# Token rows for the expert sort: from PE transposes with ACT/DVE re-splitting to DMA transposes of the fp16 state tiles

A Trainium2 kernel in raw Bass, reviewed for correctness before it was run.

## The reference

~~~python
import numpy as np
import jax
import jax.numpy as jnp
def _softmax(x, axis=-1):
    return jax.nn.softmax(x, axis=axis)
def _gelu(x):
    return jax.nn.gelu(x, approximate=True)
def _silu(x):
    return jax.nn.silu(x)
def _sigmoid(x):
    return jax.nn.sigmoid(x)
def _layernorm(x, axis=-1, eps=1e-05):
    m = jnp.mean(x, axis=axis, keepdims=True)
    v = jnp.var(x, axis=axis, keepdims=True)
    return (x - m) / jnp.sqrt(v + eps)
def _scatter_add(tgt, idx, src, axis=0):
    return tgt.at[idx].add(src)
def _segment_sum(src, seg, n):
    return jax.ops.segment_sum(src, seg, n)
kernel_name = 'mk_adaln_ffn_d1_seqx_r4_41576d'
def setup_inputs(seed: int=0):
    np.random.seed(seed)
    _w = jnp.asarray
    def _rec_inputs():
        import jax
        import jax.numpy as jnp
        _rk = jax.random.key(seed)
        x = -7.109e-05 + 0.9999 * jax.random.normal(jax.random.fold_in(_rk, 1), (2, 1024, 256), jnp.float32)
        _lenS = 1024 - jax.random.randint(jax.random.fold_in(_rk, 7), (2,), 0, max(1, 1024 // 4) + 1, jnp.int32)
        _lenS2 = 1024 - jax.random.randint(jax.random.fold_in(_rk, 8), (2,), 0, max(1, 1024 // 4) + 1, jnp.int32)
        cond_1024 = -0.00356592 + 0.997978 * jax.random.normal(jax.random.fold_in(_rk, 11), (2, 256), jnp.float32)
        return (x, cond_1024)
    x, cond_1024 = _rec_inputs()
    def _L0_cond_setup():
        import jax, jax.numpy as jnp
        import numpy as np
        N, T, D, H = (128, 128, 256, 256)
        key = jax.random.key(seed)
        k1, k2, k3, k4 = jax.random.split(key, 4)
        x = jax.random.normal(k1, (N, T, D), dtype=jnp.float32)
        h0 = jax.random.normal(k2, (N, H), dtype=jnp.float32)
        Wx = jax.random.normal(k3, (D, H), dtype=jnp.float32) / np.sqrt(D)
        Wh = jax.random.normal(k4, (H, H), dtype=jnp.float32) / np.sqrt(H)
        b = jnp.zeros((H,), dtype=jnp.float32)
        return {'x': x, 'h0': h0, 'Wx': Wx, 'Wh': Wh, 'b': b}
    _L0_cond_all = _L0_cond_setup()
    _L0_cond_in = {k: v for k, v in _L0_cond_all.items() if k in ('Wx', 'Wh', 'b')}
    del _L0_cond_all
    def _L0_ffn_setup():
        import jax, jax.numpy as jnp
        import numpy as np
        D_MODEL = 256
        N_EXPERTS = 8
        TOP_K = 2
        HIDDEN = 4 * D_MODEL
        key = jax.random.key(seed)
        ks = jax.random.split(key, 6)
        B, S = (2, 512)
        x = jax.random.normal(ks[0], (B, S, D_MODEL), dtype=jnp.float32)
        shared_w1 = jax.random.normal(ks[1], (HIDDEN, D_MODEL), dtype=jnp.float32) * 0.02
        shared_w2 = jax.random.normal(ks[2], (D_MODEL, HIDDEN), dtype=jnp.float32) * 0.02
        experts_w1 = jax.random.normal(ks[3], (N_EXPERTS, HIDDEN, D_MODEL), dtype=jnp.float32) * 0.02
        experts_w2 = jax.random.normal(ks[4], (N_EXPERTS, D_MODEL, HIDDEN), dtype=jnp.float32) * 0.02
        gate_w = jax.random.normal(ks[5], (N_EXPERTS, D_MODEL), dtype=jnp.float32) * 0.02
        return {'x': x, 'shared_w1': shared_w1, 'shared_w2': shared_w2, 'experts_w1': experts_w1, 'experts_w2': experts_w2, 'gate_w': gate_w}
    _L0_ffn_all = _L0_ffn_setup()
    _L0_ffn_in = {k: v for k, v in _L0_ffn_all.items() if k in ('shared_w1', 'shared_w2', 'experts_w1', 'experts_w2', 'gate_w')}
    del _L0_ffn_all
    return {'x': x, 'cond_1024': cond_1024, 'L0_cond_Wx': _L0_cond_in['Wx'], 'L0_cond_Wh': _L0_cond_in['Wh'], 'L0_cond_b': _L0_cond_in['b'], 'L0_ffn_shared_w1': _L0_ffn_in['shared_w1'], 'L0_ffn_shared_w2': _L0_ffn_in['shared_w2'], 'L0_ffn_experts_w1': _L0_ffn_in['experts_w1'], 'L0_ffn_experts_w2': _L0_ffn_in['experts_w2'], 'L0_ffn_gate_w': _L0_ffn_in['gate_w']}
def reference(x, cond_1024, L0_cond_Wx, L0_cond_Wh, L0_cond_b, L0_ffn_shared_w1, L0_ffn_shared_w2, L0_ffn_experts_w1, L0_ffn_experts_w2, L0_ffn_gate_w):
    import jax
    import jax.numpy as jnp
    def _L0_cond_ref(x, h0, Wx, Wh, b):
        import jax, jax.numpy as jnp
        import numpy as np
        N, T, D, H = (128, 128, 256, 256)
        xp = jnp.einsum('ntd,dh->nth', x, Wx) + b
        def step(prev_h, xp_t):
            next_h = jnp.tanh(xp_t + prev_h @ Wh)
            return (next_h, next_h)
        _, h = jax.lax.scan(step, h0, jnp.swapaxes(xp, 0, 1))
        return jnp.swapaxes(h, 0, 1)
    def _L0_ffn_ref(x, shared_w1, shared_w2, experts_w1, experts_w2, gate_w):
        import jax, jax.numpy as jnp
        import numpy as np
        D_MODEL = 256
        N_EXPERTS = 8
        TOP_K = 2
        HIDDEN = 4 * D_MODEL
        B, S, D = x.shape
        T = B * S
        x_flat = x.reshape(T, D)
        shared = jnp.einsum('td,dh->th', x_flat, shared_w1.T)
        shared = jnp.einsum('th,hd->td', jax.nn.silu(shared), shared_w2.T)
        gate_logits = x_flat @ gate_w.T
        top_k_gates, top_k_idx = jax.lax.top_k(gate_logits, TOP_K)
        top_k_gates = jax.nn.softmax(top_k_gates, axis=1)
        gates = jnp.zeros((T, N_EXPERTS), dtype=x.dtype)
        gates = gates.at[jnp.arange(T)[:, None], top_k_idx].set(top_k_gates)
        h = jnp.einsum('td,ehd->teh', x_flat, experts_w1)
        expert_out = jnp.einsum('teh,edh->ted', jax.nn.silu(h), experts_w2)
        selected = jnp.einsum('ted,te->td', expert_out, gates)
        return (shared + selected).reshape(B, S, D)
    x = x + _L0_ffn_ref(_L0_cond_ref(x, cond_1024, L0_cond_Wx, L0_cond_Wh, L0_cond_b), L0_ffn_shared_w1, L0_ffn_shared_w2, L0_ffn_experts_w1, L0_ffn_experts_w2, L0_ffn_gate_w)
    return x
_drawn_inputs = setup_inputs
def setup_inputs(seed=0):
    import zlib
    import numpy as np
    out = dict(_drawn_inputs(seed))
    spreads = {'L0_cond_b': (0.0, 0.395)}
    factors = {'cond_1024': 8.0}
    for name, (base, spread) in spreads.items():
        noise = np.random.default_rng([zlib.crc32(name.encode()), seed]).standard_normal(out[name].shape)
        drawn = base * np.exp(spread * noise) if base else spread * noise
        out[name] = jnp.asarray(drawn.astype(out[name].dtype))
    for name, factor in factors.items():
        out[name] = (out[name] * factor).astype(out[name].dtype)
    return out
~~~

## The kernel before

This version passed the check below.

Parts that the change does not touch are left out, as marked.

~~~python
from contextlib import ExitStack
import numpy as np
import concourse.bass as bass
from concourse import mybir
F32 = mybir.dt.float32
F16 = mybir.dt.float16
BF16 = mybir.dt.bfloat16
U32 = mybir.dt.uint32
ALU = mybir.AluOpType
ACT = mybir.ActivationFunctionType
AX = mybir.AxisListType
P = 128
B, T, D = 2, 1024, 256
HID = 1024
E = 8
SHARED = 0
TOP = 2
K = D // P
Q = HID // P
NTOK = B * T
C = P // B
L = T // C
COLS = C * B
EXACT_ROUNDS = 2
SPECULATIVE_ROUNDS = 1 + EXACT_ROUNDS
MAX_F16 = 65504.0
TOLERANCE = 2.0 ** -18
EXPECTED_SAME = P * K * (COLS - B)
TILES = NTOK // P
SLOT_TILES = (TOP * NTOK + E * (P - 1)) // P
COMMON_TILES = SLOT_TILES // 4 * 4 + 1
LOOPED = COMMON_TILES // 4 * 4 - 4
ALL_TILES = TILES + SLOT_TILES
META = 4
ROW = D + META
SORT_RING = 8
BANK = 512
BLOCK = 2 * COLS
BLOCKS = NTOK // BLOCK
ARRIVALS = ((0, 1), (1, 2), (2, 4), (4, BLOCKS))
HALVES = HID // BANK
TPB = BANK // P
WCOLS = K * HID + Q * D
MATRIX = WCOLS // 2
CHUNK = BANK
CHUNKS = WCOLS // CHUNK
WIDE = 2 * CHUNK
WIDES = WCOLS // WIDE
FFNS = E + 1
EXPONENT = 14
STATE_SCALE = float(2 ** EXPONENT)
LEAST_MAX = 2.0 ** -40
EXPONENT_MASK = 0x7F800000
SCALE_BITS = float((EXPONENT + 2 * 127) << 23)
UP_UNSCALE = 2.0 ** (-2 * EXPONENT)
HIDDEN_SCALE = 1.0 / D
DOWN_UNSCALE = D * 2.0 ** (-2 * EXPONENT)
RING = 4
SPACE = 2 * K * NTOK + 2 * HID - 512
AHEAD = 2
SORT_FROM = 2
SORT_TILES = TILES // 2
EARLY_WIDES = 6 * WIDES - 2
BOUND_BATCHES = ((0, 2), (2, 3), (3, 4), (4, 5), (5, 6), (6, FFNS))
FOUND_BY_DVE = BOUND_BATCHES[0][1]
WIDE_FINDS_FROM = FOUND_BY_DVE + L // CHUNKS
SPLIT_FROM = 6
LATE_WIDES = BOUND_BATCHES[-1][0] * WIDES
LATE_SPLITS = tuple(range(LATE_WIDES + (3 * n + 1) // 2, LATE_WIDES + (3 * n + 4) // 2) for n in range(TILES - 2 - SPLIT_FROM))
def found_upto(f):
    return (min(f, WIDE_FINDS_FROM) - FOUND_BY_DVE) * CHUNKS + max(f - WIDE_FINDS_FROM, 0) * WIDES
LAST = FFNS - 1
def build(nc, x_cols, x_rows, h0_cols, wx, wh, bias, weights, gate_cols, out):
    ctx = ExitStack()
    with ctx:
        def sb(name, shape, dt=F32):
            return ctx.enter_context(nc.sbuf_tensor(name, shape, dt))
        def sem(name):
            return ctx.enter_context(nc.semaphore(name))
        sorted_rows = nc.dram_tensor("sorted_rows", [SLOT_TILES, P, ROW], F32).ap()
# ... lines 81 to 97 left out
        gate_sb = sb("gate_sb", [P, K, E])
        identity = sb("identity", [P, P])
        before = sb("before", [P, P])
        ones = sb("ones", [P, P])
        pad_row = sb("pad_row", [P, ROW])
        iota_e = sb("iota_e", [P, E])
        iota_full = sb("iota_full", [P, TILES])
# ... lines 105 to 108 left out
        same_count_u = sb("same_count_u", [P, 1], U32)
        x16 = sb("x16", [P, RING, 2, K, P], F16)
        guess = x16[:, 0]
        wh_guess = x16[:, 1].rearrange("p a k n -> p (a k n)").rearrange("p (k n) -> p k n", k=K)
        at = [0]
        def carve(*shape):
            n = int(np.prod(shape))
            v = space[:, at[0]:at[0] + n]
            at[0] += n
            assert at[0] <= SPACE
            if len(shape) == 1:
                return v
            if len(shape) == 2:
                return v.rearrange("p (a b) -> p a b", a=shape[0])
            return v.rearrange("p (a b c) -> p a b c", a=shape[0], b=shape[1])
        hr = carve(SORT_RING, ROW)
        hr16 = hr.rearrange("p u r -> p (u r)").bitcast(F16).rearrange("p (u r) -> p u r", u=SORT_RING)
        after_rows = at[0]
        at[0] = RING * ROW
        onehot = carve(TOP, TILES, E)
        picked = carve(TILES, E)
        earlier = carve(E, TILES)
        per_tile = carve(E, TILES)
        running = carve(E, TILES)
        restart = carve(E, TILES)
        slot_of = carve(E, TILES)
        assert at[0] <= after_rows
        at[0] = after_rows
        ys = carve(RING, D)
        magnitudes = ys[:, 2:4].rearrange("p u d -> p (u d)").bitcast(BF16)
# ... lines 139 to 142 left out
        x_res = carve(2, D)
        slots_u = carve(TILES, TOP).bitcast(U32)
        meta = carve(TILES, META)
        sorted_meta = carve(SLOT_TILES, META)
# ... lines 147 to 155 left out
        drift_ok = hidden[:, n_drift:2 * n_drift].rearrange("p (k n) -> p k n", k=K)
        routing_at = at[0]
        logits = carve(TILES, E)
        best_from = at[0]
        best = carve(TILES, E)
        best_at = carve(TILES, E).bitcast(U32)
        chosen = carve(TOP, TILES)
        gap = carve(TILES)
        half_tanh = carve(TILES)
        masked = space[:, best_from:best_from + TOP * TILES * E].rearrange("p (t e) -> p t e", e=E)
        filled = logits.rearrange("p t e -> p (t e)").rearrange("p (e t) -> p e t", e=E)
        tiles_of = carve(E)
        tiles_upto = carve(E)
        base = carve(E)
        slots = carve(TOP, TILES)
        ended = carve(SLOT_TILES, E)
        is_expert = ended
        differs = space[:, routing_at:routing_at + SLOT_TILES - 1]
        scale_parts = space[:, routing_at:routing_at + SLOT_TILES * E].rearrange("p (t e) -> p t e", e=E)
        Z = [[ctx.enter_context(nc.psum_tensor(f"z{p}{m}", [P, BANK], F32)) for m in range(K)] for p in range(2)]
        PY = [ctx.enter_context(nc.psum_tensor(f"py{u}", [P, BANK], F32)) for u in range(2)]
        ahead = [Z[0], Z[1], PY]
        PX, PX1 = (ctx.enter_context(nc.psum_tensor(f"px{u}", [P, BANK], F32)) for u in range(2))
        row_bank = [PX, PX1]
        wx_in, wh_in, x_in = sem("wx_in"), sem("wh_in"), [sem(f"x_in{n}") for n in range(len(ARRIVALS))]
        bias_in, h0_in, gate_in = sem("bias_in"), sem("h0_in"), sem("gate_in")
        w_in = [sem(f"w_in{f}") for f in range(FFNS)]
        bound_ok, found = sem("bound_ok"), sem("found")
        bound_all_ok, split_ok, high_ok = sem("bound_all_ok"), sem("split_ok"), sem("high_ok")
        x_res_in = [sem(f"x_res_in{u}") for u in range(2)]
        xs_in = [sem(f"xs_in{u}") for u in range(RING)]
        consts = sem("consts")
        identity_ok, pad_ok = sem("identity_ok"), sem("pad_ok")
# ... lines 189 to 197 left out
        x_hi_general, x_lo_general, up_mm_general, logits_general = (
            sem(n) for n in "x_hi_general x_lo_general up_mm_general logits_general".split())
        tiles_ok = sem("tiles_ok")
        logits_mm, gap_ok, tanh_ok, picked_ok, prefix_mm, prefix_read, routed = (
            sem(n) for n in "logits_mm gap_ok tanh_ok picked_ok prefix_mm prefix_read routed".split())
        chain = sem("chain")
        x_hi_ok, x_lo_ok, up_mm, hidden_ok, h_hi_ok, h_lo_ok, down_mm, y_ok = (
            sem(n) for n in "x_hi_ok x_lo_ok up_mm hidden_ok h_hi_ok h_lo_ok down_mm y_ok".split())
        turned = [[sem(f"turned_{part}{p}") for p in range(2)] for part in ("hi", "lo")]
        row_mm, row_hi, row_ok, row_copied = sem("row_mm"), sem("row_hi"), sem("row_ok"), sem("row_copied")
        sorted_ok = [sem(f"sorted_ok{u}") for u in range(SORT_RING)]
        meta_in, idx_ok, idx_step = sem("meta_in"), sem("idx_ok"), sem("idx_step")
        stored = [sem(f"stored{u}") for u in range(RING)]
        added = [sem(f"added{u}") for u in range(RING)]
        padded, padded_out = sem("padded"), sem("padded_out")
        pool_waited, sp_waited, act_waited = sem("pool_waited"), sem("sp_waited"), sem("act_waited")
        block = ctx.enter_context(nc.Block())
        GENERAL_ROUNDS = C - EXACT_ROUNDS
        def outs_of(t):
            return 16 * (t // RING) if t >= RING else None
        def column(k, j):
            return states[:, k, bass.ds(j, 1), :].rearrange("p a n -> p (a n)")
        def weight(f, at, n, part):
            c, start = divmod(at, WIDE)
            return w_split[:, bass.ds(f * (2 * WCOLS) + (2 * c + part) * WIDE + start, n)]
        highs_by_act = [late[0] for late in LATE_SPLITS]
# ... lines 224 to 230 left out
        def _(sp):
            sp.dma_start(wx_sb, wx).then_inc(wx_in, 16)
            for n, (start, end) in enumerate(ARRIVALS):
                columns = slice(start * BLOCK, end * BLOCK)
                sp.dma_start(xT[:, :, columns], x_cols[:, :, columns].rearrange("k p n -> p k n")).then_inc(x_in[n], 16)
                if n == 0:
                    sp.dma_start(bias_sb[:], bias).then_inc(bias_in, 16)
                    sp.dma_start(wh_sb, wh).then_inc(wh_in, 16)
                    sp.dma_start(states[:, :, 0, 0:B], h0_cols).then_inc(h0_in, 16)
            sp.dma_start(gate_sb[:], gate_cols).then_inc(gate_in, 16)
            for f in range(FFNS):
                sp.dma_start(w_slots[:, f * CHUNKS + 2:(f + 1) * CHUNKS + 2].rearrange("p s c -> p (s c)"),
                             weights[f]).then_inc(w_in[f], 16)
            sp.wait_ge(pad_ok, 3)
            sp.dma_start(sorted_rows.rearrange("t p r -> p t r"),
                         pad_row[:].unsqueeze(1).broadcast_to([P, SLOT_TILES, ROW])).then_inc(padded, 16)
            sp.dma_start(out[NTOK:NTOK + P, :], pad_row[:, 0:D]).then_inc(padded_out, 16)
            def tile_of(dram, t):
                return dram[bass.ds(t, 1), :, :].rearrange("a p d -> (a p) d")
            def turn(g, p):
                for part, ready in ((0, h_hi_ok), (1, h_lo_ok)):
                    sp.wait_ge(ready, g * HALVES + HALVES)
                    sp.sem_inc(sp_waited, 1)
                    if part == 0 and not (isinstance(g, int) and g < AHEAD):
                        sp.wait_ge(down_mm, g - 1)
                        sp.sem_inc(sp_waited, 1)
                    sp.dma_start_transpose(hiddenT[:, p, part], hidden_rows[p][:, part]).then_inc(turned[part][p], 16)
            sorted_x = sorted_rows.rearrange("t p r -> (t p) r").bitcast(F16).rearrange("(t p) r -> t p r", p=P)
            def load(t, u):
                sp.wait_ge(up_mm, (t + (TILES - RING + 1)) * HALVES)
                sp.sem_inc(sp_waited, 1)
                sp.dma_start_transpose(x16[:, u].rearrange("p a k n -> p (a k) n"),
                                       sorted_x[bass.ds(t, 1), :, 0:2 * D].rearrange("a p d -> (a p) d")).then_inc(xs_in[u], 16)
            def load_meta(start, tiles):
                sp.dma_start(sorted_meta[:, bass.ds(start, tiles)],
                             sorted_rows[bass.ds(start, tiles), :, D:D + META].rearrange("t p r -> p t r")).then_inc(meta_in, 16)
            for g in range(TILES):
                turn(g, g % 2)
                if g == TILES - 3:
                    for u in range(SORT_RING):
                        sp.wait_ge(sorted_ok[u], 16 * TOP * TILES // SORT_RING)
                    load(0, 0)
                    load(1, 1)
                    load_meta(0, 2 * RING)
                elif g > TILES - 3:
                    load(g - TILES + RING, g - TILES + RING)
            for t in range(RING):
                turn(TILES + t, t % 2)
                load(t + RING, t)
            with sp.Fori(1, LOOPED // RING) as i:
                for u in range(RING):
                    turn(i * RING + (TILES + u), u % 2)
                    load(i * RING + (RING + u), u)
                    if u == 0:
                        sp.wait_ge(idx_ok, i + 1)
                        sp.sem_inc(sp_waited, 1)
                        load_meta(i * RING + RING, RING)
            for t in range(LOOPED, COMMON_TILES):
# ... lines 289 to 291 left out
                if t == LOOPED:
                    sp.wait_ge(idx_ok, LOOPED // RING + 1)
                    load_meta(LOOPED + RING, SLOT_TILES - LOOPED - RING)
            used = sp.value_load(used_u[0:1, 0:1], min_val=1, max_val=SLOT_TILES)
            with sp.If(used > COMMON_TILES):
                for t in range(COMMON_TILES, SLOT_TILES):
                    turn(TILES + t, t % 2)
            for t in range(COMMON_TILES, SLOT_TILES):
                sp.wait_ge(xs_in[t % RING], 16 * (t // RING + 1))
        @block.gpsimd
        def _(pool):
            nc.gpsimd.memset(identity[:], 0.0).then_inc(identity_ok, 1)
            nc.gpsimd.memset(before[:], 1.0).then_inc(identity_ok, 1)
            nc.gpsimd.memset(pad_row[:], 0.0).then_inc(pad_ok, 1)
# ... lines 306 to 319 left out
            nc.gpsimd.iota(pad_row[:, D:D + 1], pattern=[[1, 1]], base=NTOK, channel_multiplier=1,
                           allow_small_or_imprecise_dtypes=True).then_inc(pad_ok, 2)
            def waited(semaphore, value):
                pool.wait_ge(semaphore, value)
                pool.sem_inc(pool_waited, 1)
# ... lines 325 to 332 left out
                                               P, bass.bass_isa.ReduceOp.max).then_inc(bound_all_ok, 1)
            for n in range(len(BOUND_BATCHES) - 1):
                reduce_bounds(n)
            reduce_bounds(len(BOUND_BATCHES) - 1)
            pool.wait_ge(routed, 1)
            pool.wait_ge(padded, 16)
            for t in range(TILES):
                if t >= SORT_RING:
                    pool.wait_ge(row_copied, t - SORT_RING + 1)
                waited(row_ok, t + 1)
                for k in range(TOP):
                    nc.gpsimd.indirect_dma_start(
                        out=sorted_slots, out_offset=bass.IndirectOffsetOnAxis(slots_u[:, t, k:k + 1], 0),
                        in_=hr[:, t % SORT_RING], in_offset=None).then_inc(sorted_ok[t % SORT_RING], 16)
                if RING <= t < TILES - RING:
                    u = t - RING
                    waited(sorted_ok[u], 16 * TOP)
                    nc.gpsimd.tensor_copy(hr[:, u, D:ROW], meta[:, u + SORT_RING]).then_inc(row_copied, 1)
            pool.wait_ge(tiles_ok, 1)
            used = pool.value_load(used_u[0:1, 0:1], min_val=1, max_val=SLOT_TILES)
            def add(t):
                u = t % RING
                waited(idx_ok, t // RING + 1)
                if 1 <= t <= RING:
                    waited(added[(t - 1) % RING], outs_of(t + 3))
                elif t:
                    neighbour = pool.value_load(neighbour_out[0:1, t:t + 1], min_val=16, max_val=outs_of(SLOT_TILES + RING))
                    waited(added[(t - 1) % RING], neighbour)
                if t >= 2:
                    waited(added[(t - 2) % RING], outs_of(t + 2))
                waited(y_ok, t + (TILES + 1))
                nc.gpsimd.indirect_dma_start(
                    out=out, out_offset=bass.IndirectOffsetOnAxis(token_idx[:, t:t + 1], 0),
                    in_=ys[:, u], in_offset=None, compute_op=ALU.add).then_inc(added[u], 16)
            def all_added(end):
                for t in range(end - RING, end):
# ... lines 369 to 380 left out
        def _(dve):
# ... lines 382 to 393 left out
            def next_start(h, count, started):
                for k in range(K):
                    dve.wait_ge(h[k], count)
                nc.vector.tensor_copy(states[:, :, 0, B:COLS], states[:, :, L, 0:COLS - B]).then_inc(started, 1)
            def find_largest(f):
                dve.wait_ge(w_in[f], 16)
# ... lines 400 to 416 left out
            def split(c, high_by_act=False):
# ... lines 418 to 422 left out
                else:
                    link(nc.vector.tensor_scalar(high, whole, scale, None, ALU.mult))
                nc.vector.scalar_tensor_tensor(low, whole, scale, high, ALU.mult, ALU.subtract).then_inc(split_ok, 1)
            def split_upto(end):
                for c in range(split_done[0], end):
# ... lines 428 to 437 left out
            for n in range(1, len(BOUND_BATCHES) - 1):
                find_scales(n)
                split_upto(min(BOUND_BATCHES[n][1] * WIDES, EARLY_WIDES))
            def states_low(g, ready=x_hi_ok, done=x_lo_ok):
                dve.wait_ge(ready, g + 1)
                nc.vector.scalar_tensor_tensor(x16[:, g % RING, 1], states[:, :, g + 1], STATE_SCALE, x16[:, g % RING, 0],
                                               ALU.mult, ALU.subtract).then_inc(done, 1)
            for g in range(2):
                states_low(g)
            for k in range(K):
                dve.wait_ge(h_ok[k], SPECULATIVE_ROUNDS * L)
            link(nc.vector.tensor_sub(drift, states[:, :, L, 0:COLS - B], states[:, :, 0, B:COLS]))
            link(nc.vector.tensor_mul(drift_ok, drift, drift))
            link(nc.vector.tensor_scalar(drift, drift_ok, TOLERANCE ** 2, None, ALU.is_le))
            nc.vector.tensor_reduce(same_count[:], drift, AX.XY, ALU.add).then_inc(drift_counted, 1)
            dve.wait_ge(drift_summed, 1)
# ... lines 454 to 456 left out
            with dve.If(same != EXPECTED_SAME):
# ... lines 458 to 460 left out
                for g in range(2):
                    states_low(g, x_hi_general, x_lo_general)
                dve.wait_ge(logits_general, 1)
            dve.engine_nop()
            def hidden_low(g, p, n, h):
                dve.wait_ge(h_hi_ok, g * HALVES + (h + 1))
                if h == 0 and n is not None:
                    dve.wait_ge(turned[1][p], n)
                half = slice(h * BANK, (h + 1) * BANK)
                nc.vector.scalar_tensor_tensor(
                    hidden_rows[p][:, 1, half], hidden[:, half],
                    tile_scales[:, bass.ds(g, 1), 1:2].rearrange("p a n -> p (a n)"),
                    hidden_rows[p][:, 0, half], ALU.mult, ALU.subtract).then_inc(h_lo_ok, 1)
            def row_low(t):
                dve.wait_ge(row_hi, t + 1)
                nc.vector.scalar_tensor_tensor(hr16[:, t % SORT_RING, D:2 * D], row_bank[t % 2][:, 0:D], STATE_SCALE,
                                               hr16[:, t % SORT_RING, 0:D], ALU.mult, ALU.subtract).then_inc(row_ok, 1)
            def shared_y(g):
                u = g % RING
                dve.wait_ge(x_res_in[u % 2], 16 * (g // 2 + 1))
                if g >= RING:
                    dve.wait_ge(stored[u], 16 * (g // RING))
                dve.wait_ge(down_mm, g + 1)
                nc.vector.scalar_tensor_tensor(ys[:, u], PY[u % 2][:, 0:D], tile_scales[:, g, 2:3], x_res[:, u % 2],
                                               ALU.mult, ALU.add).then_inc(y_ok, 1)
            def index(n, arrived, tiles=RING):
                def column(source, j):
# ... lines 488 to 501 left out
            def route_gap():
                dve.wait_ge(logits_mm, 1)
                link(nc.vector.tensor_copy(logits, PX[:, 0:TILES * E].rearrange("p (t e) -> p t e", e=E)))
                for t in range(TILES):
                    last = nc.vector.max(best[:, t], logits[:, t])
# ... lines 507 to 531 left out
            def route_slots():
                dve.wait_ge(prefix_mm, 1)
                nc.vector.tensor_copy(earlier, PX[:, P:2 * P].rearrange("p (t e) -> p e t", e=E))
                prefix = nc.vector.tensor_copy(per_tile, PX[:, 2 * P:3 * P].rearrange("p (t e) -> p e t", e=E))
                prefix.then_inc(prefix_read, 1)
                dve.wait_ge(prefix_read, 1)
                flat = lambda v: v.rearrange("p e t -> p (e t)")
                link(nc.vector.tensor_tensor_scan(flat(running), flat(restart), flat(per_tile), 0.0, ALU.mult, ALU.add))
# ... lines 540 to 544 left out
            def route_rows():
# ... lines 546 to 551 left out
                link(nc.vector.tensor_add(slot_of, slot_of, tiles_upto.unsqueeze(2).broadcast_to([P, E, TILES])))
                for k in range(TOP):
                    last = nc.vector.tensor_mul(masked[:, k * TILES:(k + 1) * TILES], onehot[:, k], slot_of.rearrange("p e t -> p t e"))
                link(last)
                nc.vector.tensor_copy(hr[:, :, D:ROW], meta[:, 0:SORT_RING])
                link(nc.vector.tensor_reduce(slots.rearrange("p k t -> p (k t)"), masked, AX.X, ALU.add))
                for k in range(TOP):
                    last = nc.vector.tensor_copy(slots_u[:, :, k], slots[:, k])
                last.then_inc(routed, 1)
            def route_tiles():
                link(nc.vector.tensor_reduce(expert_of, ended, AX.X, ALU.add))
# ... lines 563 to 565 left out
                nc.vector.scalar_tensor_tensor(neighbour_out[:, 1:SLOT_TILES], differs, 16.0, iota_outs[:, 0:SLOT_TILES - 1],
                                               ALU.mult, ALU.add)
                link(nc.vector.tensor_scalar_min(expert_of, expert_of, float(E - 1)))
                nc.vector.tensor_scalar_add(expert_u, expert_of, 1.0)
                link(nc.vector.tensor_tensor(is_expert, expert_of.unsqueeze(2).broadcast_to([P, SLOT_TILES, E]),
                                             iota_e[:].unsqueeze(1).broadcast_to([P, SLOT_TILES, E]), ALU.is_equal))
            def route_scales():
                for n in range(3):
                    link(nc.vector.tensor_mul(scale_parts, is_expert,
                                              ffn_scales[:, n, 1:FFNS].unsqueeze(1).broadcast_to([P, SLOT_TILES, E])))
                    last = nc.vector.tensor_reduce(tile_scales[:, TILES:ALL_TILES, n], scale_parts, AX.X, ALU.add)
                    if n < 2:
                        link(last)
                last.then_inc(tiles_ok, 1)
            route_gap()
            states_low(2)
            for h in range(HALVES):
                hidden_low(0, 0, None, h)
            route_best()
            route_choice()
            for g in range(1, TILES):
                n = 16 * (g // 2) if g >= 2 else None
                hidden_low(g, g % 2, n, 0)
                row = 2 * (g - 1 - SORT_FROM)
                sorting = 0 <= row < TILES
                if g + AHEAD < TILES:
                    states_low(g + AHEAD)
                if sorting:
                    row_low(row)
                hidden_low(g, g % 2, n, 1)
                if sorting:
                    row_low(row + 1)
                if g == 1:
                    route_gates()
                    route_slots()
                elif g == 2:
                    route_rows()
                elif g < TILES - 2:
                    if g == 3:
                        split_upto(LATE_WIDES)
                    elif g == 4:
                        find_scales(5)
                        route_tiles()
                    elif g == 5:
                        route_scales()
                if g >= AHEAD:
# ... lines 612 to 638 left out
        def _(act):
# ... lines 640 to 661 left out
            def next_start(r, ends):
                for k in range(K):
                    act.wait_ge(h_ok[k], r * L)
                act.sem_inc(act_waited, 1)
                nc.scalar.copy(states[:, :, 0, B:COLS], ends[:, :, 0:COLS - B]).then_inc(start_ok, 1)
            def step_pair(z, h, r, i, p, find_at=None, chunks=1, starts_next=False):
                for u in range(2):
                    for m in range(K):
# ... lines 670 to 673 left out
                    if find_at is not None:
                        act.wait_ge(h[0], i * 2 + (r * L + u + 1))
                        find_bound(i * (2 * chunks) + (find_at + u * chunks), chunks)
            def shared_rows(g, done):
                nc.scalar.mul(x16[:, g % RING, 0], states[:, :, g + 1], STATE_SCALE).then_inc(done, 1)
            next_start(1, guess[:, L % 2])
            for r in range(1, SPECULATIVE_ROUNDS):
# ... lines 681 to 706 left out
            with act.If(same != EXPECTED_SAME):
# ... lines 708 to 713 left out
                for g in range(2):
                    shared_rows(g, x_hi_general)
                act.wait_ge(up_mm_general, 2 * HALVES)
            def tile_scale(g, n):
                return tile_scales[:, bass.ds(g, 1), n:n + 1].rearrange("p a n -> p (a n)")
            def hidden_half(g, p, n, h):
                act.wait_ge(up_mm, g * HALVES + (h + 1))
                if not (isinstance(g, int) and g == 0):
                    act.wait_ge(h_lo_ok, (g - 1) * HALVES + (h + 1))
                act.sem_inc(act_waited, 1)
                half = slice(h * BANK, (h + 1) * BANK)
                nc.scalar.activation(hidden[:, half], Z[p][h][:], ACT.Silu, scale=tile_scale(g, 0)).then_inc(hidden_ok, 1)
                act.wait_ge(hidden_ok, g * HALVES + (h + 1))
                if h == 0 and n is not None:
                    act.wait_ge(turned[0][p], n)
                act.sem_inc(act_waited, 1)
                nc.scalar.mul(hidden_rows[p][:, 0, half], hidden[:, half], tile_scale(g, 1)).then_inc(h_hi_ok, 1)
            def sort_row(t):
                act.wait_ge(row_mm, t + 1)
                if t == RING:
                    act.wait_ge(routed, 1)
                if t >= SORT_RING:
                    act.wait_ge(sorted_ok[t % SORT_RING], 16 * TOP)
                nc.scalar.mul(hr16[:, t % SORT_RING, 0:D], row_bank[t % 2][:, 0:D], STATE_SCALE).then_inc(row_hi, 1)
            def store(g):
                u = g % RING
                act.wait_ge(y_ok, g + 1)
                nc.scalar.dma_start(out_tiles[g], ys[:, u]).then_inc(stored[u], 16)
                if g + 2 < TILES:
                    nc.scalar.dma_start(x_res[:, u % 2], x_tiles[g + 2]).then_inc(x_res_in[u % 2], 16)
            def sorted_y(t, u, outs, indexed):
                act.wait_ge(down_mm, t + (TILES + 1))
                if outs is None:
                    act.wait_ge(stored[u], 16 * TILES // RING)
                else:
                    act.wait_ge(added[u], outs)
                act.sem_inc(act_waited, 1)
                act.wait_ge(idx_ok, indexed)
                nc.scalar.mul(ys[:, u], PY[u % 2][:, 0:D], y_scale[:, bass.ds(t, 1)]).then_inc(y_ok, 1)
            act.wait_ge(split_ok, 1)
            hidden_half(0, 0, None, 0)
            shared_rows(2, x_hi_ok)
            hidden_half(0, 0, None, 1)
            for n in range(2):
                nc.scalar.dma_start(x_res[:, n], x_tiles[n]).then_inc(x_res_in[n], 16)
            act.wait_ge(gap_ok, 1)
            nc.scalar.activation(half_tanh, gap, ACT.Tanh, scale=0.5).then_inc(tanh_ok, 1)
            for g in range(1, TILES):
                row = 2 * (g - 1 - SORT_FROM)
                sorting = 0 <= row < TILES
                n = 16 * (g // 2) if g >= 2 else None
                hidden_half(g, g % 2, n, 0)
                if g + AHEAD < TILES:
                    shared_rows(g + AHEAD, x_hi_ok)
                elif g + 1 == TILES:
                    act.wait_ge(tiles_ok, 1)
                if sorting:
                    sort_row(row)
                hidden_half(g, g % 2, n, 1)
                if sorting:
                    sort_row(row + 1)
                if g <= WIDES // 2:
                    c = WIDES // 2 + g - 1
                    act.wait_ge(found, found_upto(LAST) + c)
                    find_last(c)
                if SPLIT_FROM <= g < TILES - 2:
                    c = highs_by_act[g - SPLIT_FROM]
                    whole, high, low, scale = wide(c)
                    act.wait_ge(split_ok, c)
                    nc.scalar.mul(high, whole, scale).then_inc(high_ok, 1)
                if g > AHEAD:
                    store(g - AHEAD - 1)
# ... lines 786 to 812 left out
        def _(pe):
# ... lines 814 to 903 left out
            pe.wait_ge(split_ok, WIDES)
            pe.wait_ge(x_hi_ok, 1)
            pe.wait_ge(x_lo_ok, 1)
            up_half(0, SHARED, 0, up_mm)
            pe.wait_ge(drift_counted, 1)
            pe.wait_ge(consts, 6)
            nc.tensor.matmul(PY[0][:, 0:1], ones[:], same_count[:], start=True, stop=True).then_inc(drift_summed, 1)
            up_half(0, SHARED, 1, up_mm)
            pe.wait_ge(x_hi_ok, 2)
            pe.wait_ge(x_lo_ok, 2)
            for h in range(HALVES):
                up_half(1, SHARED, h, up_mm)
            pe.wait_ge(drift_known, 1)
            same = pe.value_load(same_count_u[0:1, 0:1], min_val=0, max_val=EXPECTED_SAME)
            with pe.If(same != EXPECTED_SAME):
# ... lines 919 to 928 left out
                for p in range(2):
                    for h in range(HALVES):
                        up_half(p, SHARED, h, up_mm_general)
            def up(g, u, f, arrived=None):
                if arrived is None:
                    pe.wait_ge(x_hi_ok, g + 1)
                    pe.wait_ge(x_lo_ok, g + 1)
                else:
                    pe.wait_ge(xs_in[u], arrived)
# ... lines 938 to 941 left out
            def prefix_sums():
                pe.wait_ge(picked_ok, 1)
                for n, m in enumerate((before, ones)):
                    last = nc.tensor.matmul(PX[:, (n + 1) * P:(n + 2) * P], m[:], picked.rearrange("p t e -> p (t e)"),
                                            start=True, stop=True)
                last.then_inc(prefix_mm, 1)
            def down(g, p, n, f):
                if not (isinstance(g, int) and g < 2):
                    pe.wait_ge(y_ok, g - 1)
                for low in range(2):
                    if low and isinstance(g, int) and g == 0:
                        prefix_sums()
                    pe.wait_ge(turned[low][p], n)
                    for q in range(Q):
                        for part in range(1 if low else 2):
                            last = nc.tensor.matmul(PY[p][:, 0:D], hiddenT[:, p, low, q], weight(f, MATRIX + q * D, D, part),
                                                    start=q == 0 and not low and part == 0,
                                                    stop=q == Q - 1 and low == 1)
                last.then_inc(down_mm, 1)
            def rows(t):
                if t >= 2:
                    pe.wait_ge(row_ok, t - 1)
                for k in range(K):
                    last = nc.tensor.transpose(row_bank[t % 2][:, k * P:(k + 1) * P], states[:, k, t + 1], identity[:])
                last.then_inc(row_mm, 1)
            def expert(t):
                return pe.value_load(expert_u[0:1, bass.ds(t, 1)], min_val=1, max_val=E)
            for g in range(TILES):
                sorting = SORT_FROM <= g < SORT_FROM + SORT_TILES
                if g == SORT_FROM:
                    pe.wait_ge(prefix_read, 1)
                if sorting:
                    rows(2 * (g - SORT_FROM))
                if g + AHEAD == TILES:
                    pe.wait_ge(split_ok, FFNS * WIDES)
                    pe.wait_ge(tiles_ok, 1)
                if g + AHEAD < TILES:
                    up(g + AHEAD, (g + AHEAD) % RING, SHARED)
                else:
                    up(g + AHEAD, (g + AHEAD) % RING, expert(g + AHEAD - TILES), 16)
                if sorting:
                    rows(2 * (g - SORT_FROM) + 1)
                down(g, g % 2, 16 * (g // 2 + 1), SHARED)
            def iteration(t, u, n, arrived, up_next=True):
                if up_next:
                    up(TILES + t + AHEAD, (u + AHEAD) % RING, expert(t + AHEAD), arrived)
                down(TILES + t, u % 2, n, expert(t))
            with pe.Fori(0, LOOPED // RING) as i:
                for u in range(RING):
                    iteration(i * RING + u, u, i * 32 + 16 * ((u + TILES) // 2 + 1), i * 16 + 16 * (1 + (u + AHEAD) // RING))
            for t in range(LOOPED, COMMON_TILES):
# ... lines 993 to 1000 left out
def kernel(**inputs):
# ... lines 1002 to 1006 left out
    x = a["x"].reshape(B, C, L, D)
    w1 = _np.concatenate([a["L0_ffn_shared_w1"][None], a["L0_ffn_experts_w1"]])
    w2 = _np.concatenate([a["L0_ffn_shared_w2"][None], a["L0_ffn_experts_w2"]])
    w1 = w1.reshape(E + 1, HID, K, P).transpose(0, 3, 2, 1).reshape(E + 1, P, K * HID)
    w2 = w2.reshape(E + 1, D, Q, P).transpose(0, 3, 2, 1).reshape(E + 1, P, Q * D)
# ... lines 1012 to 1023 left out
    for name, v in laid.items():
        arrays[name] = _np.ascontiguousarray(v)
        args.append(nc.dram_tensor(name, v.shape, _mybir.dt.from_np(v.dtype), kind="ExternalInput").ap())
    rows = NTOK + P
    args.append(nc.dram_tensor("out", (rows, D), F32, kind="ExternalOutput").ap())
# ... lines 1029 to 1033 left out
~~~

## The change

The row-major copy of each state tile, which Pool scatters to the experts, is now made by a DMA transpose of the fp16 high and low halves already held in `x16`. The PE transposes, the two PSUM row banks' use, and the ACT and DVE passes that split the rows again all go away. `hr` slots are padded to `ROW_PITCH` so that each starts on a 32-byte boundary. `x16` tiles are produced one tile earlier (`STATES_AT`), and the transposes are placed among the hidden-layer transposes on SP (`ROWS_AT`).

~~~diff
--- before.py
+++ after.py
@@ -32,8 +32,9 @@
 LOOPED = COMMON_TILES // 4 * 4 - 4
 ALL_TILES = TILES + SLOT_TILES
 META = 4
 ROW = D + META
+ROW_PITCH = ROW + 4
 SORT_RING = 8
 BANK = 512
 BLOCK = 2 * COLS
 BLOCKS = NTOK // BLOCK
@@ -57,10 +58,10 @@
 DOWN_UNSCALE = D * 2.0 ** (-2 * EXPONENT)
 RING = 4
 SPACE = 2 * K * NTOK + 2 * HID - 512
 AHEAD = 2
-SORT_FROM = 2
-SORT_TILES = TILES // 2
+ROWS_AT = {0: (0, 1, 2), 1: (3,), 3: (4, 5), 4: (6, 7), **{t - 3: (t,) for t in range(8, TILES)}}
+STATES_AT = {0: (2, 3), **{t - 3: (t,) for t in range(4, TILES)}}
 EARLY_WIDES = 6 * WIDES - 2
 BOUND_BATCHES = ((0, 2), (2, 3), (3, 4), (4, 5), (5, 6), (6, FFNS))
 FOUND_BY_DVE = BOUND_BATCHES[0][1]
 WIDE_FINDS_FROM = FOUND_BY_DVE + L // CHUNKS
@@ -120,12 +121,12 @@
                 return v
             if len(shape) == 2:
                 return v.rearrange("p (a b) -> p a b", a=shape[0])
             return v.rearrange("p (a b c) -> p a b c", a=shape[0], b=shape[1])
-        hr = carve(SORT_RING, ROW)
+        hr = carve(SORT_RING, ROW_PITCH)
         hr16 = hr.rearrange("p u r -> p (u r)").bitcast(F16).rearrange("p (u r) -> p u r", u=SORT_RING)
         after_rows = at[0]
-        at[0] = RING * ROW
+        at[0] = RING * ROW_PITCH
         onehot = carve(TOP, TILES, E)
         picked = carve(TILES, E)
         earlier = carve(E, TILES)
         per_tile = carve(E, TILES)
@@ -174,10 +175,9 @@
         scale_parts = space[:, routing_at:routing_at + SLOT_TILES * E].rearrange("p (t e) -> p t e", e=E)
         Z = [[ctx.enter_context(nc.psum_tensor(f"z{p}{m}", [P, BANK], F32)) for m in range(K)] for p in range(2)]
         PY = [ctx.enter_context(nc.psum_tensor(f"py{u}", [P, BANK], F32)) for u in range(2)]
         ahead = [Z[0], Z[1], PY]
-        PX, PX1 = (ctx.enter_context(nc.psum_tensor(f"px{u}", [P, BANK], F32)) for u in range(2))
-        row_bank = [PX, PX1]
+        PX = ctx.enter_context(nc.psum_tensor("px", [P, BANK], F32))
         wx_in, wh_in, x_in = sem("wx_in"), sem("wh_in"), [sem(f"x_in{n}") for n in range(len(ARRIVALS))]
         bias_in, h0_in, gate_in = sem("bias_in"), sem("h0_in"), sem("gate_in")
         w_in = [sem(f"w_in{f}") for f in range(FFNS)]
         bound_ok, found = sem("bound_ok"), sem("found")
@@ -203,9 +203,10 @@
         chain = sem("chain")
         x_hi_ok, x_lo_ok, up_mm, hidden_ok, h_hi_ok, h_lo_ok, down_mm, y_ok = (
             sem(n) for n in "x_hi_ok x_lo_ok up_mm hidden_ok h_hi_ok h_lo_ok down_mm y_ok".split())
         turned = [[sem(f"turned_{part}{p}") for p in range(2)] for part in ("hi", "lo")]
-        row_mm, row_hi, row_ok, row_copied = sem("row_mm"), sem("row_hi"), sem("row_ok"), sem("row_copied")
+        row_in = [sem(f"row_in{u}") for u in range(RING)]
+        row_copied = sem("row_copied")
         sorted_ok = [sem(f"sorted_ok{u}") for u in range(SORT_RING)]
         meta_in, idx_ok, idx_step = sem("meta_in"), sem("idx_ok"), sem("idx_step")
         stored = [sem(f"stored{u}") for u in range(RING)]
         added = [sem(f"added{u}") for u in range(RING)]
@@ -263,10 +264,20 @@
                                        sorted_x[bass.ds(t, 1), :, 0:2 * D].rearrange("a p d -> (a p) d")).then_inc(xs_in[u], 16)
             def load_meta(start, tiles):
                 sp.dma_start(sorted_meta[:, bass.ds(start, tiles)],
                              sorted_rows[bass.ds(start, tiles), :, D:D + META].rearrange("t p r -> p t r")).then_inc(meta_in, 16)
+            def turn_row(t):
+                sp.wait_ge(x_lo_ok, t + 1)
+                if t == RING:
+                    sp.wait_ge(routed, 1)
+                if t >= SORT_RING:
+                    sp.wait_ge(sorted_ok[t % SORT_RING], 16 * TOP)
+                sp.dma_start_transpose(hr16[:, t % SORT_RING, 0:2 * D].rearrange("p (a n) -> p a n", n=P),
+                                       x16[:, t % RING].rearrange("p a k n -> p (a k n)")).then_inc(row_in[t % RING], 16)
             for g in range(TILES):
                 turn(g, g % 2)
+                for t in ROWS_AT.get(g, ()):
+                    turn_row(t)
                 if g == TILES - 3:
                     for u in range(SORT_RING):
                         sp.wait_ge(sorted_ok[u], 16 * TOP * TILES // SORT_RING)
                     load(0, 0)
@@ -338,13 +349,13 @@
             pool.wait_ge(padded, 16)
             for t in range(TILES):
                 if t >= SORT_RING:
                     pool.wait_ge(row_copied, t - SORT_RING + 1)
-                waited(row_ok, t + 1)
+                waited(row_in[t % RING], 16 * (t // RING + 1))
                 for k in range(TOP):
                     nc.gpsimd.indirect_dma_start(
                         out=sorted_slots, out_offset=bass.IndirectOffsetOnAxis(slots_u[:, t, k:k + 1], 0),
-                        in_=hr[:, t % SORT_RING], in_offset=None).then_inc(sorted_ok[t % SORT_RING], 16)
+                        in_=hr[:, t % SORT_RING, 0:ROW], in_offset=None).then_inc(sorted_ok[t % SORT_RING], 16)
                 if RING <= t < TILES - RING:
                     u = t - RING
                     waited(sorted_ok[u], 16 * TOP)
                     nc.gpsimd.tensor_copy(hr[:, u, D:ROW], meta[:, u + SORT_RING]).then_inc(row_copied, 1)
@@ -470,12 +481,8 @@
                 nc.vector.scalar_tensor_tensor(
                     hidden_rows[p][:, 1, half], hidden[:, half],
                     tile_scales[:, bass.ds(g, 1), 1:2].rearrange("p a n -> p (a n)"),
                     hidden_rows[p][:, 0, half], ALU.mult, ALU.subtract).then_inc(h_lo_ok, 1)
-            def row_low(t):
-                dve.wait_ge(row_hi, t + 1)
-                nc.vector.scalar_tensor_tensor(hr16[:, t % SORT_RING, D:2 * D], row_bank[t % 2][:, 0:D], STATE_SCALE,
-                                               hr16[:, t % SORT_RING, 0:D], ALU.mult, ALU.subtract).then_inc(row_ok, 1)
             def shared_y(g):
                 u = g % RING
                 dve.wait_ge(x_res_in[u % 2], 16 * (g // 2 + 1))
                 if g >= RING:
@@ -577,25 +584,20 @@
                     if n < 2:
                         link(last)
                 last.then_inc(tiles_ok, 1)
             route_gap()
-            states_low(2)
+            for t in STATES_AT[0]:
+                states_low(t)
             for h in range(HALVES):
                 hidden_low(0, 0, None, h)
             route_best()
             route_choice()
             for g in range(1, TILES):
                 n = 16 * (g // 2) if g >= 2 else None
                 hidden_low(g, g % 2, n, 0)
-                row = 2 * (g - 1 - SORT_FROM)
-                sorting = 0 <= row < TILES
-                if g + AHEAD < TILES:
-                    states_low(g + AHEAD)
-                if sorting:
-                    row_low(row)
+                for t in STATES_AT.get(g, ()):
+                    states_low(t)
                 hidden_low(g, g % 2, n, 1)
-                if sorting:
-                    row_low(row + 1)
                 if g == 1:
                     route_gates()
                     route_slots()
                 elif g == 2:
@@ -727,15 +729,8 @@
                 if h == 0 and n is not None:
                     act.wait_ge(turned[0][p], n)
                 act.sem_inc(act_waited, 1)
                 nc.scalar.mul(hidden_rows[p][:, 0, half], hidden[:, half], tile_scale(g, 1)).then_inc(h_hi_ok, 1)
-            def sort_row(t):
-                act.wait_ge(row_mm, t + 1)
-                if t == RING:
-                    act.wait_ge(routed, 1)
-                if t >= SORT_RING:
-                    act.wait_ge(sorted_ok[t % SORT_RING], 16 * TOP)
-                nc.scalar.mul(hr16[:, t % SORT_RING, 0:D], row_bank[t % 2][:, 0:D], STATE_SCALE).then_inc(row_hi, 1)
             def store(g):
                 u = g % RING
                 act.wait_ge(y_ok, g + 1)
                 nc.scalar.dma_start(out_tiles[g], ys[:, u]).then_inc(stored[u], 16)
@@ -751,28 +746,24 @@
                 act.wait_ge(idx_ok, indexed)
                 nc.scalar.mul(ys[:, u], PY[u % 2][:, 0:D], y_scale[:, bass.ds(t, 1)]).then_inc(y_ok, 1)
             act.wait_ge(split_ok, 1)
             hidden_half(0, 0, None, 0)
-            shared_rows(2, x_hi_ok)
+            for t in STATES_AT[0]:
+                shared_rows(t, x_hi_ok)
             hidden_half(0, 0, None, 1)
             for n in range(2):
                 nc.scalar.dma_start(x_res[:, n], x_tiles[n]).then_inc(x_res_in[n], 16)
             act.wait_ge(gap_ok, 1)
             nc.scalar.activation(half_tanh, gap, ACT.Tanh, scale=0.5).then_inc(tanh_ok, 1)
             for g in range(1, TILES):
-                row = 2 * (g - 1 - SORT_FROM)
-                sorting = 0 <= row < TILES
                 n = 16 * (g // 2) if g >= 2 else None
                 hidden_half(g, g % 2, n, 0)
-                if g + AHEAD < TILES:
-                    shared_rows(g + AHEAD, x_hi_ok)
-                elif g + 1 == TILES:
+                for t in STATES_AT.get(g, ()):
+                    act.wait_ge(row_in[t % RING], 16 * (t // RING))
+                    shared_rows(t, x_hi_ok)
+                if g + 1 == TILES:
                     act.wait_ge(tiles_ok, 1)
-                if sorting:
-                    sort_row(row)
                 hidden_half(g, g % 2, n, 1)
-                if sorting:
-                    sort_row(row + 1)
                 if g <= WIDES // 2:
                     c = WIDES // 2 + g - 1
                     act.wait_ge(found, found_upto(LAST) + c)
                     find_last(c)
@@ -957,31 +948,18 @@
                             last = nc.tensor.matmul(PY[p][:, 0:D], hiddenT[:, p, low, q], weight(f, MATRIX + q * D, D, part),
                                                     start=q == 0 and not low and part == 0,
                                                     stop=q == Q - 1 and low == 1)
                 last.then_inc(down_mm, 1)
-            def rows(t):
-                if t >= 2:
-                    pe.wait_ge(row_ok, t - 1)
-                for k in range(K):
-                    last = nc.tensor.transpose(row_bank[t % 2][:, k * P:(k + 1) * P], states[:, k, t + 1], identity[:])
-                last.then_inc(row_mm, 1)
             def expert(t):
                 return pe.value_load(expert_u[0:1, bass.ds(t, 1)], min_val=1, max_val=E)
             for g in range(TILES):
-                sorting = SORT_FROM <= g < SORT_FROM + SORT_TILES
-                if g == SORT_FROM:
-                    pe.wait_ge(prefix_read, 1)
-                if sorting:
-                    rows(2 * (g - SORT_FROM))
                 if g + AHEAD == TILES:
                     pe.wait_ge(split_ok, FFNS * WIDES)
                     pe.wait_ge(tiles_ok, 1)
                 if g + AHEAD < TILES:
                     up(g + AHEAD, (g + AHEAD) % RING, SHARED)
                 else:
                     up(g + AHEAD, (g + AHEAD) % RING, expert(g + AHEAD - TILES), 16)
-                if sorting:
-                    rows(2 * (g - SORT_FROM) + 1)
                 down(g, g % 2, 16 * (g // 2 + 1), SHARED)
             def iteration(t, u, n, arrived, up_next=True):
                 if up_next:
                     up(TILES + t + AHEAD, (u + AHEAD) % RING, expert(t + AHEAD), arrived)
~~~

## The check

The check is the build for the chip, then a run in the instruction-level simulator with its race detector on. The run must end, and the outputs must be finite and agree with the reference within bounds. The ways it can end:

A. it passes
B. a data race: two accesses to the same memory (SBUF, PSUM or DRAM) that nothing orders, a PSUM bank conflict among them
C. a semaphore race: a wait that different increments can meet, or an increment or clear that is not ordered with a wait and can change what the wait sees
D. deadlock or hang: instructions wait on each other for ever, whether the build finds the cycle, the simulator stops, or the run times out
E. NaN or inf turns up in an output or on the way
F. wrong values: finite, but they differ from the reference by more than the check allows
G. a read of memory that was never written or still holds another tile's data, or an access out of bounds
H. the build refuses the kernel: no space, an operand or instruction that the hardware rules do not allow, or a check of the builder such as low-precision accumulation
I. the chip stops the program with an error

## The review, before the run

**Layout.** `x16[:, u]` flattens to index `(part*2+k)*128 + token`. The output `hr16[:, s, 0:2*D]` is viewed as `p (a n)` with `n=P`. Token row `n` therefore holds high k0, high k1, low k0, low k1, which is the order the old ACT/DVE pair wrote and the one `load` transposes back. The call has the same form as `turn`, with 4 blocks where `turn` has 8. Values are the same fp16 split of the same states.

**Alignment.** 264 floats make 1056 bytes, which is 33·32. The old 1040 bytes would have put odd slots off the 32-byte SBUF alignment that the Trainium skill's DMA page asks of a transpose. The four pad floats are written by neither the transposes nor the meta copies. The scatter reads `hr[:, t % SORT_RING, 0:ROW]`, so it does not read them either.

**Overlay in slots 4–7.** The routing arrays start at 1056 and end at 1056+1024 = 2080, within 2112. The `hr[:, :, D:ROW]` copy lands at 1312 (`picked`), 1576 (`per_tile`), 1840 (`restart`) and 2104 (past `slot_of`). These are the same victims as before, all dead by then. `turn_row(4)` waits for `routed`, and rows 5–7 follow it on SP.

**Slots 0–3 are written earlier.** They are now written after `turn(0)` instead of from ACT's g=3 on. The h_hi/h_lo waits of `turn(0)` follow all recurrence matmuls on PE and the drift branch. No visible routing array lies below 1056, but this region is no longer ordered after DVE's g=1 routing work.

**x16 reuse.**
- At iteration g, ACT writes tile g+3 over tile g-1.
- For PE, `hidden_half(g, ..., 0)` has waited `up_mm >= 2g+1`, so `up(g-1)` is finished.
- For the DMA, `act.wait_ge(row_in[t % RING], 16 * (t // RING))` means `turn_row(t-4)` has landed.
- DVE's low write follows through `x_hi_ok`. Its older read of the high half is covered because `turn_row` waited on `x_lo_ok`.
- `load(0..3)` overwrites tiles 12–15 after every `sorted_ok[u] >= 64`, which implies that their transposes finished.

**hr reuse.** `turn_row(t>=8)` waits `sorted_ok[t%8] >= 32`, so both scatters of tile t-8 are complete. Pool's meta copy touches columns 256–259; the transpose writes 0–255.

**Semaphore counts.**
- Each `row_in[u]` gets four increments of 16.
- `turn_row(t)` cannot issue before `turn_row(t-4)` completes, because ACT waits on it before producing tile t. No two increments of one `row_in` are in flight together.
- Pool waits 16, 32, 48, 64; ACT waits 16, 32, 48.

**Deadlock.** ACT at g needs row g-1.
- g=1..3 need rows 0–2, after `turn(0)`.
- g=4 needs row 3, after `turn(1)`.
- g=5,6 need rows 4,5, after `turn(3)` and `routed` (DVE g=2).
- g=7,8 need rows 6,7, after `turn(4)`.
- g=9..12 need rows 8–11, after `turn(5..8)` plus the scatters of tiles 0–3.

Each points to strictly earlier work. On SP, row t≥8 follows `turn(t-3)`, whose h_lo wait implies `states_low(t)` is done. `ROWS_AT` covers 0–15 by g=12, before the g=13 wait. `STATES_AT` covers 2–15 by g=12, always ahead of PE's `up(g+2)`.

**Dropped waits.** PE's `prefix_read` wait protected only PX reuse, and the row transposes that reused PX are gone. ACT's `routed` wait moved to SP. Pool's ordering on meta and `slots_u` still comes from `routed`. `shared_y(2)` over `magnitudes` should still be ordered by `h_hi_ok`.

**Transpose streams.** All DMA transposes remain on SP, so no second stream is in flight.

**Least trust.** Everything carved from `after_rows` on moves by 32 floats. `ys`, and so `magnitudes`, shifts too, and some carves and the placement of `xT`, `wx_sb` and `wh_sb` are not shown. A tight early overlay or the `SPACE` assertion could be hit. The visible carves plus plausible sizes leave room, and the magnitudes now end at 3136. `turn_row` also puts two waits straight before a transpose without `sp_waited`; other single-wait DMAs do the same.

Chances: A 0.81, B 0.06, C 0.02, D 0.03, E 0.01, F 0.02, G 0.01, H 0.03, I 0.01.

Forecast: A

## The result

The version passed the check. It also gave the right result on a Trainium2 chip.

## An earlier try

An earlier version of this change was refused by the build:

~~~text
AssertionError: DMA transpose output space starts 16 bytes past a 32-byte boundary of its SBUF partition; it must start on one, or hardware writes part of the output 32 bytes too far, past its end.
  line 1006, in kernel: build(nc, *args)
  line 230, in build: @block.sync
  line 278, in _: turn_row(t)
  line 273, in turn_row: sp.dma_start_transpose(hr16[:, t % SORT_RING, 0:2 * D].rearrange("p (a n) -> p a n", n=P),
~~~

From that version to this one:

~~~diff
--- before.py
+++ after.py
@@ -27,18 +27,19 @@
 TOLERANCE = 2.0 ** -18
 EXPECTED_SAME = P * K * (COLS - B)
 TILES = NTOK // P
 SLOT_TILES = (TOP * NTOK + E * (P - 1)) // P
 COMMON_TILES = SLOT_TILES // 4 * 4 + 1
 LOOPED = COMMON_TILES // 4 * 4 - 4
 ALL_TILES = TILES + SLOT_TILES
 META = 4
 ROW = D + META
+ROW_PITCH = ROW + 4
 SORT_RING = 8
 BANK = 512
 BLOCK = 2 * COLS
 BLOCKS = NTOK // BLOCK
 ARRIVALS = ((0, 1), (1, 2), (2, 4), (4, BLOCKS))
 HALVES = HID // BANK
 TPB = BANK // P
 WCOLS = K * HID + Q * D
 MATRIX = WCOLS // 2
@@ -115,22 +116,22 @@
             n = int(np.prod(shape))
             v = space[:, at[0]:at[0] + n]
             at[0] += n
             assert at[0] <= SPACE
             if len(shape) == 1:
                 return v
             if len(shape) == 2:
                 return v.rearrange("p (a b) -> p a b", a=shape[0])
             return v.rearrange("p (a b c) -> p a b c", a=shape[0], b=shape[1])
-        hr = carve(SORT_RING, ROW)
+        hr = carve(SORT_RING, ROW_PITCH)
         hr16 = hr.rearrange("p u r -> p (u r)").bitcast(F16).rearrange("p (u r) -> p u r", u=SORT_RING)
         after_rows = at[0]
-        at[0] = RING * ROW
+        at[0] = RING * ROW_PITCH
         onehot = carve(TOP, TILES, E)
         picked = carve(TILES, E)
         earlier = carve(E, TILES)
         per_tile = carve(E, TILES)
         running = carve(E, TILES)
         restart = carve(E, TILES)
         slot_of = carve(E, TILES)
         assert at[0] <= after_rows
         at[0] = after_rows
@@ -347,19 +348,19 @@
             pool.wait_ge(routed, 1)
             pool.wait_ge(padded, 16)
             for t in range(TILES):
                 if t >= SORT_RING:
                     pool.wait_ge(row_copied, t - SORT_RING + 1)
                 waited(row_in[t % RING], 16 * (t // RING + 1))
                 for k in range(TOP):
                     nc.gpsimd.indirect_dma_start(
                         out=sorted_slots, out_offset=bass.IndirectOffsetOnAxis(slots_u[:, t, k:k + 1], 0),
-                        in_=hr[:, t % SORT_RING], in_offset=None).then_inc(sorted_ok[t % SORT_RING], 16)
+                        in_=hr[:, t % SORT_RING, 0:ROW], in_offset=None).then_inc(sorted_ok[t % SORT_RING], 16)
                 if RING <= t < TILES - RING:
                     u = t - RING
                     waited(sorted_ok[u], 16 * TOP)
                     nc.gpsimd.tensor_copy(hr[:, u, D:ROW], meta[:, u + SORT_RING]).then_inc(row_copied, 1)
             pool.wait_ge(tiles_ok, 1)
             used = pool.value_load(used_u[0:1, 0:1], min_val=1, max_val=SLOT_TILES)
             def add(t):
                 u = t % RING
                 waited(idx_ok, t // RING + 1)
~~~

## Why

**Slot pitch, the place the earlier try decides.** The earlier version carved `hr` with `ROW` = 260 floats per slot, which is 1040 bytes, or 32·32 + 16. Its build refused the transpose output as "16 bytes past a 32-byte boundary".

`ROWS_AT[0]` starts with rows 0 and 1, so slot 1 is the first slot off the boundary. `ROW_PITCH = ROW + 4` gives 264 floats, 1056 bytes, 33·32, and every slot then starts on the boundary. The Trainium skill's DMA page states the same rule for a transpose.

**What the pitch drags with it.** The overlay moved too: `at[0] = RING * ROW_PITCH`. With `RING * ROW` it would start at float 1040 while slot 3 covers 792 to 1055, so `onehot` would share columns 248 to 263 of slot 3, of which the transpose writes 248 to 255. `turn_row(3)` follows `turn(1)`, and DVE still reads `onehot` in `route_rows` at g == 2. That would have been a race (not run).

The scatter was narrowed to `hr[:, t % SORT_RING, 0:ROW]`. Without the slice it would take in the four pad floats, which neither the transposes nor the meta copies write, for a row that is `ROW` wide (not run).

**`x16` has a new reader.** In trip g ACT writes tile g+3 into the slot of tile g-1.
- PE is finished with that tile: `act.wait_ge(up_mm, g * HALVES + (h + 1))` at h = 0 needs 2g+1, and `up(g-1)` ends at 2g.
- The DMA is finished with it: `act.wait_ge(row_in[t % RING], 16 * (t // RING))`. Without this wait ACT could overwrite a tile while its transpose still reads it (not run).
- DVE's low half follows ACT through `x_hi_ok`.

`load` later overwrites tiles 12 to 15. Before it SP waits for every `sorted_ok[u]` to reach 64. Each scatter waited for its `row_in`, so those transposes have landed.

**`hr` reuse.** `turn_row` for t ≥ 8 waits for `sorted_ok[t % SORT_RING]` ≥ 32, which is both scatters of tile t-8. The meta copies write columns 256 to 259 and the transposes write 0 to 255, so they may overlap in time.

**Semaphore counts.** `row_in[u]` gets four increments of 16. Row t+4 needs `x_lo_ok` of tile t+4, and that tile is written only after ACT saw row t complete. Two increments of one `row_in` are never in flight together.

**No cycle.** On ACT the row wait of trip g stands before the second `hidden_half` of that trip. On SP `turn(g)` stands before any row of `ROWS_AT[g]` and waits for that half. For g = 1 to 12, a row g-1 listed at `ROWS_AT[g]` would therefore deadlock (not run).

The table keeps clear of this. Rows 0 to 2 come after `turn(0)` and serve g = 1 to 3. Row 3 comes after `turn(1)` and serves g = 4. Rows 4 and 5 come after `turn(3)`, rows 6 and 7 after `turn(4)`, and row t ≥ 8 after `turn(t-3)`; rows 4 to 11 serve g = 5 to 12, and no ACT row wait needs rows 12 to 15.

In the other direction, `states_low(t)` precedes the low half that `turn(t-3)` waits for, so the row's input is ready by then.

**Values.** Flattened `x16` is high k0, high k1, low k0, low k1. Turned row by row, that is the order the old ACT and DVE passes wrote, and the split formula is the same.

**Not settled.** Apart from the pitch changes, no run shows a version with a part left out, so the need for each wait is read from the code. The `routed` wait at row 4 may add little: `turn(3)` already waits for a DVE instruction that stands after `route_rows`. Whether the change is faster is not shown.

## On a chip

The version also gave the right result on a Trainium2 chip, so nothing is open for that run. By the Trainium skill's DMA page, transposes in flight from two streams can corrupt each other silently. In the printed code every DMA transpose is issued from SP, so that hazard does not arise there.

## The review in hindsight

The forecast was right. The step that matters most is the alignment line: "The old 1040 bytes would have put odd slots off the 32-byte SBUF alignment". That is the refusal the earlier try met; the 16 bytes of its message are 1040 modulo 32.

The overlay arithmetic (1056 to 2080, meta landing at 1312, 1576, 1840 and 2104), the `x16` reuse argument and the trip-by-trip deadlock table all agree with the code.

One closure is weak. The two waits before the transpose without `sp_waited` were excused because "other single-wait DMAs do the same", which is not the same case. The code has better precedents: SP already waits on all eight `sorted_ok[u]` in a row with no `sem_inc` between them, and the old `sort_row` put up to two waits straight before one instruction.

The place named as least trusted was the shift of everything carved from `after_rows` on by 32 floats. It builds and gives right results, and nothing more could be closed from the printed lines.

## What to carry to other kernels

When a compute write into a ring of slots becomes a DMA transpose, compute the byte offset of every slot modulo 32, since slot 0 can be aligned while slot 1 is not. When a pitch is padded, follow it into every overlay that starts at a multiple of the old pitch and into every reader that took the whole slot. When a buffer gains an asynchronous reader, find the wait that holds back its next writer, then check in code order that this wait cannot stand before something its own release needs.
